# A change to a kernel

A Trainium2 kernel in raw Bass. Each change is traced through the code before it is run; then its result is given, and at the end why.

## The inputs

From the reference program:

~~~python
kernel_name = 'mk_prb_d2_jaxref_r8_9d579f'
~~~

The reference program's inputs, by name, type and shape:

~~~text
L0_attn_x: float32 [16, 512, 128]
L0_attn_ln1_g: float32 [128]
L0_attn_ln1_b: float32 [128]
L0_attn_Wq: float32 [128, 1024]
L0_attn_bq: float32 [1024]
L0_attn_Wk: float32 [128, 1024]
L0_attn_bk: float32 [1024]
L0_attn_Wv: float32 [128, 1024]
L0_attn_bv: float32 [1024]
L0_attn_Wg: float32 [128, 1024]
L0_attn_bg: float32 [1024]
L0_attn_decay_logit: float32 [16]
L0_attn_Wo: float32 [1024, 128]
L0_attn_bo: float32 [128]
L0_attn_ln2_g: float32 [128]
L0_attn_ln2_b: float32 [128]
L0_attn_W1: float32 [128, 512]
L0_attn_b1: float32 [512]
L0_attn_W2: float32 [512, 128]
L0_attn_b2: float32 [128]
L0_ffn_w1_w: float32 [512, 128]
L0_ffn_w1_s: float32 [512]
L0_ffn_w2_w: float32 [512, 128]
L0_ffn_w2_s: float32 [512]
L0_ffn_h1_w: float32 [512, 512]
L0_ffn_h1_s: float32 [512]
L0_ffn_h2_w: float32 [512, 512]
L0_ffn_h2_s: float32 [512]
L0_ffn_w3_w: float32 [128, 512]
L0_ffn_w3_s: float32 [128]
L1_attn_Wq: float32 [128, 128]
L1_attn_Wk: float32 [128, 128]
L1_attn_Wv: float32 [128, 256]
L1_attn_Wg: float32 [128, 256]
L1_attn_gk_w1: float32 [128, 16]
L1_attn_gk_w2: float32 [16, 128]
L1_attn_gk_b2: float32 [128]
L1_attn_g_norm_w: float32 [64]
L1_attn_Wo: float32 [256, 128]
L1_ffn_Wq: float32 [128, 128]
L1_ffn_bq: float32 [128]
L1_ffn_Wk: float32 [128, 128]
L1_ffn_bk: float32 [128]
L1_ffn_Wv: float32 [128, 128]
L1_ffn_bv: float32 [128]
L1_ffn_Wo: float32 [128, 128]
L1_ffn_bo: float32 [128]
L1_ffn_router_w: float32 [128, 1]
L1_ffn_router_b: float32 [1]
L1_ffn_W1: float32 [4, 128, 512]
L1_ffn_b1: float32 [4, 512]
L1_ffn_W2: float32 [4, 512, 128]
L1_ffn_b2: float32 [4, 128]
L1_ffn_ln1_g: float32 [128]
L1_ffn_ln1_b: float32 [128]
L1_ffn_ln2_g: float32 [128]
L1_ffn_ln2_b: float32 [128]
~~~

## The kernel

This version passes the check below. Parts that the changes do not touch are left out, as marked.

~~~python
from contextlib import ExitStack
import concourse.bass as bass
from concourse import mybir
P = 128
BATCH, SEQ = 16, 512
TILES = SEQ // P
EPS = 1e-5
BANK = 512
F32 = mybir.dt.float32
F32R = mybir.dt.float32r
I32 = mybir.dt.int32
ALU = mybir.AluOpType
# ... lines 13 to 16 left out
HID = 512 // P
# ... lines 18 to 30 left out
def prepare_weights(nc, name, raw_dram, split_hi, split_lo, chunks, bias_products=None, psum_bias=None, by_dim=(), base=0):
    widest = max(n for _, n, _ in chunks)
    with ExitStack() as ctx:
# ... lines 34 to 66 left out
        def _(dve):
            for i, (first, n, _) in enumerate(chunks):
                w = raw[i % 2][:, 0:n * P]
                at = slice((first - base) * P, (first - base + n) * P)
# ... lines 71 to 85 left out
PREP_ROUNDS, PREP_PER_ROUND = 3, 4
# ... lines 87 to 121 left out
    _, kind, i = step
    if kind in ("v", "k", "g", "q", "h1", "w1"):
# ... lines 124 to 127 left out
def layer0_sequences(nc, psum, w_hi, w_lo, w_plain, col, bias, half_bias, decay, rows, ident, s1_half, s12_half, minus_half, eps,
                     d_x, d_x1, d_g1, d_sorted, prep_chunks, table_parts):
    with ExitStack() as ctx:
        def sb(name, shape, dt=F32):
            return ctx.enter_context(nc.sbuf_tensor("a_" + name, shape, dt))
        S = {}
        def sems(*names):
            for n in names:
                S[n] = ctx.enter_context(nc.semaphore("a_" + n))
        def cut(t):
            return slice(t * P, (t + 1) * P)
# ... lines 139 to 149 left out
        x1 = sb("x1", [P, TILES, P])
# ... lines 151 to 157 left out
        xT_hi = sb("xT_hi", [P, SEQ], F32R)
# ... lines 159 to 169 left out
        gate_t = sb("gate_t", [P, 2, SEQ])
# ... lines 171 to 187 left out
        def bank(u):
            return psum[:, bank_of[u], :]
        sems("x_in", "xr_in", "x1_out", "g1_out", "pad_set", "pad_out", "prep_in", "prep_hi", "prep_lo", "prep_out", "table_out")
        sems("P_filled", "M_filled", "T_filled", "wo_done")
        sems("gate_t", "h0_hi", "v", "t", "g1", "hT_hi", "ga", "xT_hi", "yT_hi")
        sems("stats", "mv", "xn", "xT_lo", "yT_lo", "gate_w", "h0", "h0_lo", "kv", "scan", "u", "outs", "g1_lo", "x2", "stats2",
             "mv2", "hn", "hT_lo", "x1")
        sems("rs_step", "rs", "xnb", "xb2", "rs2_step", "rs2", "acc")
# ... lines 196 to 206 left out
        def chunk(n):
            src, dst, by_dim = prep_chunks[n]
# ... lines 209 to 219 left out
        def run(eng, rounds):
            for r in range(-1, 3):
                rounds(0, r, live(r))
            with eng.Fori(3, BATCH - 1) as b:
                rounds(b, 0, order)
            for r in range(BATCH - 1, BATCH + 2):
                rounds(0, r, live(r))
        @block.sync
        def _(sp):
            def rounds(base, add, now):
                def upto(stage, per, k):
                    return counted(base, per, (add + L_OF[stage]) * per + k)
# ... lines 232 to 234 left out
                for stage, kind, i in now:
                    if stage == "W":
                        if not isinstance(base, int):
# ... lines 238 to 252 stand in the diff
                        sp.wait_ge(S["xn"], upto(stage, 1, 0))
                        sp.dma_start(xin[:, :, :], seq(x_rows, stage)).then_inc(S["x_in"], 16)
                    elif kind == "xr_ld":
                        sp.wait_ge(S["acc"], upto(stage, 1, 0))
                        sp.dma_start(xr[:, :, :], seq(x_rows, stage)).then_inc(S["xr_in"], 16)
                    elif kind == "g1_st":
                        sp.wait_ge(S["g1_lo"], upto(stage, HID, HID))
                        for part, src in enumerate((g1_hi, g1_lo)):
                            sp.dma_start(seq(d_g1[part], stage), src[:, :, :].bitcast(F32)).then_inc(S["g1_out"], 16)
                    elif kind == "x1":
                        sp.wait_ge(S["x1"], upto(stage, 1, 1))
                        sp.dma_start(seq(x1_rows, stage), x1[:, :, :]).then_inc(S["x1_out"], 16)
# ... lines 265 to 268 left out
            sp.wait_ge(S["x1_out"], 16 * BATCH)
            sp.wait_ge(S["g1_out"], 32 * BATCH)
            sp.wait_ge(S["pad_out"], 16 * (BATCH + 1))
            sp.wait_ge(S["prep_out"], 16 * len(prep_chunks))
            sp.wait_ge(S["table_out"], 16 * len(table_parts))
        @block.tensor
        def _(pe):
            def rounds(base, add, now):
                looped = not isinstance(base, int)
                def upto(stage, per, k, back=0):
                    return counted(base, per, (add - back + L_OF[stage]) * per + k)
# ... lines 280 to 366 left out
                def upto(stage, per, k):
                    return counted(base, per, (add + L_OF[stage]) * per + k)
# ... lines 369 to 428 left out
                def upto(stage, per, k):
                    return counted(base, per, (add + L_OF[stage]) * per + k)
# ... lines 431 to 533 left out
                def upto(stage, per, k):
                    return counted(base, per, (add + L_OF[stage]) * per + k)
# ... lines 536 to 573 left out
def layer0_program(nc, d_x, d_split, d_plain, d_cols, d_rows, d_ident, d_x1, d_g1, d_sorted, prep_chunks, table_parts):
    with ExitStack() as ctx:
        def sb(name, shape, dt=F32):
            return ctx.enter_context(nc.sbuf_tensor("a_" + name, shape, dt))
        def sem(name):
            return ctx.enter_context(nc.semaphore("a_" + name))
# ... lines 580 to 597 left out
        with ExitStack() as c1:
            consts_in = c1.enter_context(nc.semaphore("a_consts_in"))
            consts_done = c1.enter_context(nc.semaphore("a_consts_done"))
            tanh_done = c1.enter_context(nc.semaphore("a_tanh_done"))
            block = c1.enter_context(nc.Block())
            @block.sync
            def _(sp):
                sp.dma_start(cols[:, :], d_cols).then_inc(consts_in, 16)
# ... lines 606 to 630 left out
        with ExitStack() as c2:
            bias_done = c2.enter_context(nc.semaphore("a_bias_done"))
# ... lines 633 to 641 left out
GH, GDK, GDV = 4, 32, 64
# ... lines 643 to 649 left out
B_GZ = B_W1
# ... lines 651 to 657 left out
B_AT = {n: sum(B_COLN[:i]) for i, n in enumerate(B_COLS)}
B_NCOL = sum(B_COLN)
R_BO, R_RW, R_G1, R_B1, R_G2, R_B2 = range(6)
SPLIT_ROWS = 3 * DH1
QK_ROWS = SPLIT_ROWS + 1
# ... lines 663 to 668 stand in the diff
    at = {p: [] for p in range(PAIRS)}
    def put(p, stage, kind, i=0):
        at[p].append((stage, kind, i))
    put(0, "C2", "xnb_ld")
    put(0, "B2", "mT", 1)
    put(0, "A1", "gz")
    put(1, "C2", "pv", STEPS - 1)
    put(1, "A1", "gzexp")
    put(2, "C2", "ao", HPG - 1)
    put(2, "A1", "gzln")
# ... lines 679 to 681 left out
    put(3, "A1", "vg", 0)
    put(3, "A1r", "r1_st")
    put(4, "C2", "aoT", HPG - 1)
    put(4, "A1", "gz2")
    put(4, "B2", "m_st", 1)
    put(5, "A1", "vg", 2)
    put(5, "A1", "x1r_ld")
    put(6, "C2", "aT")
    put(7, "A1", "eexp")
    put(8, "C2", "mwo")
    put(9, "A1", "gqk")
    put(10, "C2", "norm1")
    put(11, "A1", "mv")
    put(12, "A1", "kT")
    put(12, "A0", "front")
    put(13, "A1", "U")
    put(13, "C2", "xr")
    put(20, "C2", "keys", 0)
# ... lines 700 to 707 stand in the diff
    put(15, "A1", "A", 2)
    put(16, "A0", "xT")
    put(17, "A0", "xTlo")
# ... lines 711 to 714 left out
    put(18, "F", "x1p_ld")
# ... lines 716 to 718 left out
    put(20, "A1", "vcopy", 0)
    put(21, "A0", "Bld", 0)
    put(21, "F", "gelu")
    put(21, "A1", "tanh")
    put(21, "A1", "O", 0)
    put(21, "A1", "O", 1)
# ... lines 725 to 738 stand in the diff
    put(31, "A1", "r1b")
# ... lines 740 to 745 stand in the diff
    for p in range(PAIRS):
        order += [("C", "score", p), ("B", "max", p)]
        if p >= 3 and p % 2 and p != 23:
# ... lines 749 to 755 left out
        order += at[p]
    return order
ATTN_USES = {"xT": ["xT"], "gz": ["gz"], "gqk": ["gq", "gk"], "mqk": ["mq", "mk"], "kT": ["kT"], "U": ["U"],
             "gwo": ["gwo"], "mv": ["mv"], "aT": ["aT"], "mwo": ["mwo"], "rank": ["rank"]}
def ffn_uses(step):
    _, kind, i = step
    if kind == "h2" and i % 2 == 0:
        return [f"h2{i // 2}"]
    return ["w3"] if kind == "w3" and i == 0 else []
def all_uses(step):
    return attention_uses(step) + ffn_uses(step)
def attention_uses(step):
    _, kind, i = step
    if kind in ("vg", "A"):
        return [f"{kind}{i}", f"{kind}{i + 1}"]
    if kind in ("O", "oT", "mT", "aoT"):
        return [f"{kind}{i}"]
# ... lines 773 to 779 stand in the diff
        S = {}
        def sems(*names):
            for n in names:
                S[n] = ctx.enter_context(nc.semaphore("c_" + n))
        def w_block(w, i, n=1):
            return w[:, i * P:(i + n) * P]
        def cut(t):
            return slice(t * P, (t + 1) * P)
        x1 = sb("x1", [P, TILES, P])
        g1_hi = sb("g1_hi", [P, HID, SEQ], F32R)
        g1_lo = sb("g1_lo", [P, HID, SEQ], F32R)
        h2g = sb("h2g", [P, HID, SEQ])
# ... lines 792 to 800 left out
        xT_hi = sb("xT_hi", [P, SEQ], F32R)
        xT_lo = sb("xT_lo", [P, SEQ], F32R)
        qk_hi = sb("qk_hi", [P, 2, SEQ], F32R)
        qk_lo = sb("qk_lo", [P, 2, SEQ], F32R)
        z_log = sb("z_log", [P, SEQ])
# ... lines 806 to 809 left out
        e_both = sb("e_both", [P, 2, TILES, P])
# ... lines 811 to 815 left out
        kgT = sb("kgT", [P, TILES, P])
        v_sb = sb("v_sb", [P, TILES, GH * GDV])
        gate = sb("gate", [P, TILES, GH * GDV])
# ... lines 819 to 827 left out
        o_f = sb("o_f", [P, 2, SEQ])
        v_next = sb("v_next", [P, TILES, HEADS1, DH1])
# ... lines 830 to 853 left out
        slot = sb("slot", [P, TILES])
# ... lines 855 to 860 left out
        def bank(u):
            return psum[:, bank_of[u], :]
        sems("g1_in", "x1p_in", "x1_out", "xnb_out", "xnb_in", "x1r_in", "r1_out", "qk_st", "b_in0", "b_in1", "c_in0", "c_in1", "m_in0", "m_in1",
# ... lines 864 to 870 stand in the diff
        sems("rs_step0", "rs0", "rs_step1", "rs1", "xnb", "h_scale", "h_blk", "vcopy", "o_rms", "o_g", "xg", "xf", "xr", "r1b")
        FREE = {"xT": ("xT_lo", 1, 1), "gq": ("qkg", 2, 1), "gk": ("qkg", 2, 2), "gz": ("z_min", 1, 1),
                "mq": ("qk_lo", 2, 1), "mk": ("qk_lo", 2, 2), "kT": ("kgT", 1, 1), "U": ("states", TILES - 1, TILES - 1),
                "O0": ("o_ready", 2, 1), "O1": ("o_ready", 2, 2), "oT0": ("o_f", 2, 1), "oT1": ("o_f", 2, 2),
                "gwo": ("r1", 1, 1), "mv": ("v_next", 1, 1), "mT0": ("m_neg", 2, 1), "mT1": ("m_neg", 2, 2),
                "aT": ("attn_f", 1, 1), "mwo": ("x2", 1, 1), "rank": ("place", 1, 1)}
        FREE |= {f"vg{t}": ("gate_raw", TILES, t + 1) for t in range(TILES)}
        FREE |= {f"A{h}": ("a_ready", GH, h + 1) for h in range(GH)}
# ... lines 879 to 885 stand in the diff
        xnb_rows = d_xnb.rearrange("a (t p) d -> a p t d", p=P)
        r1_rows = d_r1.rearrange("a (t p) d -> a p t d", p=P)
        block = ctx.enter_context(nc.Block())
        def run(eng, rounds):
            for r in range(-4, 2):
                rounds(0, r, live(r))
            with eng.Fori(2, BATCH - 4) as b:
                rounds(b, 0, order)
            for r in range(BATCH - 4, BATCH + 1):
# ... lines 895 to 900 stand in the diff
                at = B_AT["bq"]
                for g in range(ROWG):
                    for j in range(HPG):
                        sp.dma_start(qk_bias[32 * g + j:32 * g + 32:HPG, :],
                                     d_cols[32 * g + DH1 * j:32 * g + DH1 * j + DH1, at:at + 2]).then_inc(b_loaded, 16)
            def rows_of_ones():
                sp.wait_ge(S["ones_set"], 1)
                for j in range(HPG):
                    for t in range(TILES):
# ... lines 910 to 915 stand in the diff
                def upto(stage, per, k):
                    return counted(base, per, (add + OUT_OF[stage]) * per + k)
# ... lines 918 to 925 left out
                for stage, kind, i in now:
                    if kind == "g1_ld":
                        last = uses["F"].index(f"h2{HID - 1}") + 1
                        sp.wait_ge(S["F_filled"], upto(stage, len(uses["F"]), last - len(uses["F"])))
                        for part, dst in enumerate((g1_hi, g1_lo)):
                            sp.dma_start(dst[:, :, :].bitcast(F32), seq(d_g1[part], stage)).then_inc(S["g1_in"], 16)
                    elif kind == "x1p_ld":
                        sp.wait_ge(S["x1_out"], upto(stage, 16, 0))
                        sp.dma_start(x1[:, :, :], seq(x1_rows, stage)).then_inc(S["x1p_in"], 16)
                    elif kind == "x1":
                        sp.wait_ge(S["x1"], upto(stage, 1, 1))
                        sp.dma_start(seq(full_rows, stage), x1[:, :, :]).then_inc(S["x1_out"], 16)
# ... lines 938 to 986 left out
            sp.wait_ge(S["r1_out"], 16 * BATCH)
        @block.tensor
        def _(pe):
            def rounds(base, add, now):
                looped = not isinstance(base, int)
                def upto(stage, per, k, back=0):
                    return counted(base, per, (add - back + OUT_OF[stage]) * per + k)
# ... lines 994 to 1007 left out
                def product(out, w, x_hi, x_lo):
                    hi, lo = w_block(w_hi, w), w_block(w_lo, w)
# ... lines 1010 to 1012 left out
                def turned(out, w, width, t):
                    hi, lo = w_block(w_hi, w, width // P), w_block(w_lo, w, width // P)
                    nc.tensor.matmul(out, xT_hi[:, cut(t)], hi, start=True, stop=False)
                    nc.tensor.matmul(out, xT_hi[:, cut(t)], lo, start=False, stop=False)
                    return nc.tensor.matmul(out, xT_lo[:, cut(t)], hi, start=False, stop=True)
                for stage, kind, i in now:
                    filled = S.get(stage + "_filled")
                    if kind == "warm" and not looped:
                        if add > 0:
                            pe.wait_ge(S["x1"], BATCH)
                        for n in range(WARM):
# ... lines 1024 to 1029 stand in the diff
                            take(f"h2{c}")
                        for k in (i % 2 * 2, i % 2 * 2 + 1):
                            hi, lo = w_block(f_hi, HID * c + k), w_block(f_lo, HID * c + k)
# ... lines 1033 to 1035 left out
                        if i % 2:
                            mm.then_inc(filled, 1)
                    elif kind == "w3":
# ... lines 1039 to 1049 stand in the diff
                        take("xT")
                        for t in range(TILES):
                            mm = nc.tensor.transpose(bank("xT")[:, cut(t)], xn[:, t, :], ident[:, :])
                        mm.then_inc(filled, 1)
                    elif kind in ("gz", "gqk", "mqk"):
                        if kind == "mqk":
                            if not looped:
                                pe.wait_ge(b_loaded, 16 * (2 + ROWG * HPG))
                            pe.wait_ge(S["xT_hi"], upto(stage, 1, 1))
                            pe.wait_ge(S["xT_lo"], upto(stage, 1, 1))
                        for u, w in {"gz": (("gz", B_GZ),), "gqk": (("gq", B_GQ), ("gk", B_GK)),
                                     "mqk": (("mq", B_MQ), ("mk", B_MK))}[kind]:
                            take(u)
                            product(bank(u), w, xT_hi[:, :], xT_lo[:, :]).then_inc(filled, 1)
# ... lines 1064 to 1078 left out
                    elif kind == "U":
                        pe.wait_ge(S["kgT"], upto(stage, 1, 1))
                        pe.wait_ge(S["v_ready"], upto(stage, TILES, TILES))
# ... lines 1082 to 1098 left out
                    elif kind == "O":
# ... lines 1100 to 1104 left out
                        for t in (2 * i, 2 * i + 1):
                            at = (t % 2) * GH * GDV
# ... lines 1107 to 1121 left out
                    elif kind == "gwo":
                        pe.wait_ge(S["o_f"], upto(stage, 2, 2))
# ... lines 1124 to 1137 left out
                    elif kind == "max":
# ... lines 1139 to 1141 left out
                        j, t, g2 = i // 8, i // 2 % TILES, 1 - i % 2
# ... lines 1143 to 1152 left out
                    elif kind == "score":
# ... lines 1154 to 1159 left out
                        j, kb, g2 = i // 8, i // 2 % TILES, i % 2
# ... lines 1161 to 1176 left out
                    elif kind == "aoT":
                        pe.wait_ge(S["ao_ready"], upto(stage, HPG, i + 1))
                        take(f"aoT{i}")
                        for t in range(TILES):
                            mm = nc.tensor.transpose(bank(f"aoT{i}")[:, cut(t)], ao_sb[:, i % 2, cut(t)], ident[:, :])
                        mm.then_inc(filled, 1)
                    elif kind == "aT":
                        pe.wait_ge(S["attn"], upto(stage, HPG, HPG))
                        take("aT")
                        for t in range(TILES):
                            mm = nc.tensor.transpose(bank("aT")[:, cut(t)], attn[:, t, :], ident[:, :])
                        mm.then_inc(filled, 1)
                    elif kind == "mwo":
                        pe.wait_ge(S["attn_f"], upto(stage, 1, 1))
                        take("mwo")
                        for t in range(TILES):
# ... lines 1193 to 1199 stand in the diff
            def rounds(base, add, now):
                def upto(stage, per, k):
                    return counted(base, per, (add + OUT_OF[stage]) * per + k)
# ... lines 1203 to 1205 left out
                for stage, kind, i in now:
                    if kind == "h2" and i % 2:
                        c = i // 2
                        turn_on(f"h2{c}")
                        nc.scalar.copy(h2g[:, c, :], bank(f"h2{c}")).then_inc(S["g2_raw"], 1)
                    elif kind == "gelu":
                        act.wait_ge(S["g2_raw"], upto(stage, HID, HID))
                        for c in range(HID):
                            nc.scalar.activation(h2g[:, c, :], h2g[:, c, :], ACT.Gelu, scale=f_scale[:, c:c + 1]).then_inc(S["g2"], 1)
                    elif kind == "tanh":
                        act.wait_ge(S["gate_raw"], upto(stage, TILES, TILES))
                        act.wait_ge(S["qkg"], upto(stage, 2, 2))
                        act.wait_ge(S["states"], upto(stage, TILES - 1, TILES - 1))
                        nc.scalar.activation(e_both[:, :, :, :].rearrange("p w t d -> p (w t d)"),
                                             gate[:, :, :].rearrange("p t d -> p (t d)"), ACT.Tanh, scale=0.5).then_inc(S["gate_t"], 1)
                        act.preload_act_table_set("natural_log_exp_and_others")
                    elif kind == "xT":
                        act.wait_ge(S["A1_filled"], upto(stage, len(uses["A1"]), uses["A1"].index("mv") + 1 - len(uses["A1"])))
                        turn_on("xT")
                        nc.scalar.copy(xT_hi[:, :], bank("xT")).then_inc(S["xT_hi"], 1)
                    elif kind == "gz":
                        turn_on("gz")
                        act.wait_ge(S["logsig"], upto(stage, 1, 0))
                        nc.scalar.activation(z_log[:, :], bank("gz"), ACT.Abs, bias=col("gk_b2")).then_inc(S["z_abs"], 1)
                    elif kind == "gzexp":
                        act.wait_ge(S["z_abs"], upto(stage, 1, 1))
                        nc.scalar.activation(z_log[:, :], z_log[:, :], ACT.Exp, scale=-1.0).then_inc(S["z_exp"], 1)
                    elif kind == "gzln":
                        act.wait_ge(S["z_exp"], upto(stage, 1, 1))
                        nc.scalar.activation(z_log[:, :], z_log[:, :], ACT.Ln, bias=1.0).then_inc(S["z_log"], 1)
                    elif kind == "vg":
                        for t in (i, i + 1):
                            turn_on(f"vg{t}")
                            nc.scalar.copy(v_sb[:, t, :], bank(f"vg{t}")[:, 0:GH * GDV]).then_inc(S["v_ready"], 1)
                            act.wait_ge(S["o_g"], upto(stage, 1, 0))
                            nc.scalar.copy(gate[:, t, :], bank(f"vg{t}")[:, GH * GDV:]).then_inc(S["gate_raw"], 1)
                    elif kind == "eexp":
                        act.wait_ge(S["mid"], upto(stage, 1, 1))
                        act.wait_ge(S["h_blk"], upto(stage, 1, 0))
                        act.wait_ge(S["gate"], upto(stage, 1, 0))
# ... lines 1246 to 1248 left out
                        nc.scalar.activation(e_last[:, :], cum[:, :, P - 1], ACT.Exp, scale=1.0 / 16).then_inc(S["e_ready"], 1)
                    elif kind == "mqk":
                        if isinstance(base, int):
                            act.wait_ge(b_loaded, 16 * (2 + ROWG * HPG))
                        act.wait_ge(S["qk_st"], upto(stage, 384, 0))
                        for w, u in enumerate(("mq", "mk")):
                            turn_on(u)
                            nc.scalar.activation(qk_hi[:, w, :], bank(u), ACT.Identity,
                                                 bias=qk_bias[:, w:w + 1]).then_inc(S["qk_hi"], 1)
                    elif kind == "kT":
                        turn_on("kT")
                        nc.scalar.copy(kgT[:, :, :], bank("kT").rearrange("p (t d) -> p t d", t=TILES)).then_inc(S["kgT"], 1)
                    elif kind == "osquare":
                        act.wait_ge(S["o_ready"], upto(stage, 2, i + 1))
                        act.wait_ge(S["A1_filled"], upto(stage, len(uses["A1"]), uses["A1"].index("oT1") + 1 - len(uses["A1"])))
                        nc.scalar.activation(o_n[:, 2 * i:2 * i + 2, :], o_sb[:, 2 * i:2 * i + 2, :], ACT.Square).then_inc(S["o_square"], 1)
                    elif kind == "oT":
                        turn_on(f"oT{i}")
                        nc.scalar.copy(o_f[:, i, :], bank(f"oT{i}")).then_inc(S["o_f"], 1)
# ... lines 1268 to 1293 left out
        def _(dve):
# ... lines 1295 to 1306 left out
            def rounds(base, add, now):
                def upto(stage, per, k):
                    return counted(base, per, (add + OUT_OF[stage]) * per + k)
# ... lines 1310 to 1327 left out
                for stage, kind, i in now:
                    if kind == "x1":
                        turn_on("w3")
                        dve.wait_ge(S["x1p_in"], upto(stage, 16, 16))
                        nc.vector.tensor_tensor(x1[:, :, :], bank("w3").rearrange("p (t d) -> p t d", t=TILES), x1[:, :, :],
                                                ALU.add).then_inc(S["x1"], 1)
                    elif kind == "front":
                        dve.wait_ge(S["x1"], upto(stage, 1, 1))
                        norm_stats(stage, 0, x1)
                    elif kind == "front2":
                        dve.wait_ge(S["xnb"], upto(stage, 1, 0))
                        norm_scale(stage, 0, x1, xn).then_inc(S["xn"], 1)
                    elif kind == "xTlo":
                        dve.wait_ge(S["xT_hi"], upto(stage, 1, 1))
                        nc.vector.tensor_tensor(xT_lo[:, :], bank("xT"), xT_hi[:, :].bitcast(F32),
                                                ALU.subtract).then_inc(S["xT_lo"], 1)
                    elif kind == "gz":
                        dve.wait_ge(S["z_abs"], upto(stage, 1, 1))
                        nc.vector.tensor_scalar(logsig[:, :], bank("gz"), col("gk_b2"), 0.0, ALU.add, ALU.min).then_inc(S["z_min"], 1)
                    elif kind == "gz2":
                        dve.wait_ge(S["z_log"], upto(stage, 1, 1))
                        dve.wait_ge(S["z_min"], upto(stage, 1, 1))
                        nc.vector.tensor_tensor(logsig[:, :], logsig[:, :], z_log[:, :], ALU.subtract).then_inc(S["logsig"], 1)
                        dve.wait_ge(S["logsig"], upto(stage, 1, 1))
                        dve.wait_ge(S["e_ready"], upto(stage, 1, 0))
                        for t in range(TILES):
                            ins = nc.vector.tensor_tensor_scan(cum[:, t, :], ones_row[:, :], logsig[:, t * P:(t + 1) * P], 0.0,
                                                               ALU.mult, ALU.add)
                        ins.then_inc(S["cum"], 1)
# ... lines 1357 to 1367 stand in the diff
                        nc.vector.scalar_tensor_tensor(out=qg[:, :], in0=bank("gq"), scalar=GDK ** -0.5,
                                                       in1=e_up[:, :, :].rearrange("p t d -> p (t d)"), op0=ALU.mult,
                                                       op1=ALU.mult).then_inc(S["qkg"], 1)
                        nc.vector.tensor_tensor(kg[:, :], bank("gk"), e_down[:, :, :].rearrange("p t d -> p (t d)"),
                                                ALU.mult).then_inc(S["qkg"], 1)
                    elif kind == "mqklo":
                        if isinstance(base, int):
                            dve.wait_ge(b_loaded, 16 * (2 + ROWG * HPG))
                        for w, u in enumerate(("mq", "mk")):
                            dve.wait_ge(S["qk_hi"], upto(stage, 2, w + 1))
                            nc.vector.scalar_tensor_tensor(out=qk_lo[:, w, :], in0=bank(u), scalar=qk_bias[:, w:w + 1],
                                                           in1=qk_hi[:, w, :].bitcast(F32), op0=ALU.add,
# ... lines 1380 to 1399 left out
                    elif kind == "ocopy":
                        turn_on(f"O{i}")
                        nc.vector.tensor_copy(o_sb[:, 2 * i:2 * i + 2, :],
                                              bank(f"O{i}").rearrange("p (t d) -> p t d", t=2)).then_inc(S["o_ready"], 1)
                    elif kind == "O2":
                        dve.wait_ge(S["o_square"], upto(stage, 2, 2))
# ... lines 1406 to 1420 left out
                    elif kind == "max":
                        j, t, g2 = i // 8, i // 2 % TILES, 1 - i % 2
                        dve.wait_ge(S["max_filled"], upto(stage, PAIRS, i + 1))
                        at = 8 * (j // 2) + 4 * g2 + j % 2
# ... lines 1425 to 1445 left out
                    elif kind == "keys":
# ... lines 1447 to 1455 left out
                        at = 2 + 5 * (i - 1)
# ... lines 1457 to 1463 left out
                        dve.wait_ge(S["keys"], upto(stage, 12, at + 2))
                        nc.vector.tensor_tensor(keys[:, up, :], keys[:, f, :], keys[:, src, :], ALU.is_gt).then_inc(S["keys"], 1)
                        dve.wait_ge(S["keys"], upto(stage, 12, at + 3))
# ... lines 1467 to 1483 left out
                    elif kind == "slot":
# ... lines 1485 to 1492 left out
                        nc.vector.tensor_reduce(slot[:, :], spot[:, :, :].rearrange("p e t -> p t e"), AX.X, ALU.add).then_inc(S["slot"], 1)
                        dve.wait_ge(S["slot"], upto(stage, 2, 1))
                        nc.vector.tensor_copy(slot_i[:, :], slot[:, :]).then_inc(S["slot"], 1)
            run(dve, rounds)
        @block.gpsimd
        def _(pool):
            pool.wait_ge(S["set"], 11)
            def rounds(base, add, now):
                def upto(stage, per, k):
                    return counted(base, per, (add + OUT_OF[stage]) * per + k)
# ... lines 1503 to 1510 left out
                for stage, kind, i in now:
# ... lines 1512 to 1518 left out
                    elif kind == "U":
                        pool.wait_ge(S["e_ready"], upto(stage, 1, 1))
# ... lines 1521 to 1529 left out
                    elif kind == "vcopy":
                        pool.wait_ge(S["v_next"], upto(stage, 1, 1))
                        pool.wait_ge(S["pv_done"], upto(stage, STEPS, 8 * i - 8))
                        h = slice(8 * i, 8 * i + 8)
# ... lines 1534 to 1539 stand in the diff
                    elif kind == "O3":
                        pool.wait_ge(S["o_n"], upto(stage, 1, 1))
                        pool.wait_ge(S["gate"], upto(stage, 1, 1))
                        nc.gpsimd.tensor_tensor(o_n[:, :, :], o_n[:, :, :], gate[:, :, :], ALU.mult).then_inc(S["o_g"], 1)
# ... lines 1544 to 1556 left out
                    elif kind == "scatter":
                        pool.wait_ge(S["r1_back"], upto(stage, 16, 16))
                        pool.wait_ge(S["number"], upto(stage, 1, 1))
                        pool.wait_ge(S["slot"], upto(stage, 2, 2))
# ... lines 1561 to 1565 left out
            pool.wait_ge(S["sorted"], 16 * TILES * BATCH)
# ... lines 1567 to 1571 left out
def experts(nc, psum, ident, rows, minus_half, eps, place, place0, d_sorted, d_table, d_out):
    with ExitStack() as ctx:
        def sb(name, shape, dt=F32):
            return ctx.enter_context(nc.sbuf_tensor("d_" + name, shape, dt))
        S = {}
        def sems(*names):
            for n in names:
                S[n] = ctx.enter_context(nc.semaphore("d_" + n))
        def cut(t):
            return slice(t * P, (t + 1) * P)
# ... lines 1582 to 1826 left out
def layer1(nc, d_x1, d_split, d_plain, d_cols, d_rows, d_ident, d_causal, d_gk, d_b2, d_qk, d_mrow, d_out):
    d_stack = nc.dram_tensor("stack_scratch", (BATCH, 2, P, HPG, SEQ), F32, kind="Internal").ap()
    d_g1 = nc.dram_tensor("g1_scratch", (2, BATCH, P, HID, SEQ), F32, kind="Internal").ap()
    d_f = nc.dram_tensor("f_split_scratch", (P, 2, HID * HID * P), F32, kind="Internal").ap()
    d_b = nc.dram_tensor("b_split_scratch", (P, 2, B_GZ * P), F32, kind="Internal").ap()
# ... lines 1832 to 1836 left out
    layer0_program(nc, *(HANDED[n] for n in ("x", "split", "plain", "cols", "rows", "ident", "x1")), d_g1, d_sorted,
                   prepared(d_split, d_f, d_b, d_table), plain_parts(d_plain, d_cols, d_b2, d_table))
    clear_released(nc)
    with ExitStack() as ctx:
        def sb(name, shape, dt=F32):
            return ctx.enter_context(nc.sbuf_tensor("b_" + name, shape, dt))
# ... lines 1843 to 1852 left out
        place = sb("place", [P, EXPERTS])
        token0 = sb("token0", [P, TILES])
        bo_row = sb("bo_row", [P, P])
        minus_half = sb("minus_half", [P, HEADS1])
        eps = sb("eps", [P, TILES])
        psum = ctx.enter_context(nc.psum_tensor("b_psum", [P, 8, BANK], F32))
        f_loaded = ctx.enter_context(nc.semaphore("b_f_loaded"))
        b_loaded = ctx.enter_context(nc.semaphore("b_b_loaded"))
        c2 = ctx.enter_context(ExitStack())
        f_hi = c2.enter_context(nc.sbuf_tensor("b_f_hi", [P, HID * HID * P], F32R))
        f_lo = c2.enter_context(nc.sbuf_tensor("b_f_lo", [P, HID * HID * P], F32R))
        f_w3 = c2.enter_context(nc.sbuf_tensor("b_f_w3", [P, HID * P], F32))
        f_scale = c2.enter_context(nc.sbuf_tensor("b_f_scale", [P, HID], F32))
        def col(name, i=0):
            return cols[:, B_AT[name] + i:B_AT[name] + i + 1]
        def w_block(w, i, n=1):
            return w[:, i * P:(i + n) * P]
        with ExitStack() as c1:
# ... lines 1871 to 1875 left out
            w3_in = c1.enter_context(nc.semaphore("b_w3_in"))
            ins_done = c1.enter_context(nc.semaphore("b_consts_in"))
            set_done = c1.enter_context(nc.semaphore("b_set_done"))
            wide_done = c1.enter_context(nc.semaphore("b_wide_done"))
            mm_done = c1.enter_context(nc.semaphore("b_mm_done"))
            fold_done = c1.enter_context(nc.semaphore("b_fold_done"))
            block = c1.enter_context(nc.Block())
            @block.sync
            def _(sp):
                for dst, src in ((cols[:, :], d_cols), (rows[:, :, :], d_rows), (ident[:, :], d_ident),
                                 (causal[:, :], d_causal), (gk[:, :, :], d_gk),
                                 (w_plain[:, :], d_plain[:, D_MWO * P:])):
                    sp.dma_start(dst, src).then_inc(ins_done, 16)
# ... lines 1889 to 1896 stand in the diff
            def _(dve):
                nc.vector.memset(minus_half[:, :], -0.5).then_inc(set_done, 1)
# ... lines 1899 to 1908 left out
                for k in range(GH * GDV // P):
                    w = w_block(w_plain, B_GWO + k)
                    nc.vector.tensor_scalar(w, w, col("g_norm", k), 0.5, ALU.mult, ALU.mult).then_inc(set_done, 1)
                dve.wait_ge(w3_in, 48)
                for k in range(HID):
                    nc.vector.tensor_tensor(w_block(f_w3, k), w_block(f_w3, k), w3_row[:, :], ALU.mult).then_inc(set_done, 1)
# ... lines 1915 to 1920 left out
                nc.vector.tensor_copy(w_block(w_hi, B_GZ), gz[:, :]).then_inc(fold_done, 1)
                dve.wait_ge(fold_done, 2)
                nc.vector.tensor_tensor(w_block(w_lo, B_GZ), gz[:, :], w_block(w_hi, B_GZ).bitcast(F32),
                                        ALU.subtract).then_inc(fold_done, 1)
            @block.tensor
            def _(pe):
                pe.wait_ge(wide_done, 2)
                nc.tensor.matmul(psum[:, 2, 0:1], causal[:, :], one[:, :], start=True, stop=True).then_inc(mm_done, 1)
                nc.tensor.matmul(psum[:, 0, 0:P], bv_wide[:, :], w_block(w_plain, B_MWO), start=True, stop=True).then_inc(mm_done, 1)
# ... lines 1930 to 1936 stand in the diff
    import numpy as np
    import concourse.bacc as _bacc
# ... lines 1939 to 1977 left out
    x1 = nc.dram_tensor("x1_scratch", (BATCH, SEQ, P), F32, kind="Internal").ap()
# ... lines 1979 to 1986 left out
~~~

## The check

Each version is built for the chip and then run in the instruction-level simulator with its race detector on. The run must end, and the outputs must be finite and agree with the reference within bounds. A version can fail by a data race, a semaphore race, a deadlock, NaN or inf, wrong values, a read of memory that it has not written, or a refusal by the build. The simulator fills memory that was never written with NaN and refuses most reads of bytes that still belong to an earlier tile.

## Change 1, to the kernel above

~~~diff
--- before.py
+++ after.py
@@ -238,15 +238,16 @@
                             continue
                         n = PREP_PER_ROUND * add + i
                         src, dst, _, _, _, width = chunk(n)
-                        if n == PREP_PER_ROUND and kind == "prep_ld":
-                            for d, plain in table_parts:
-                                sp.dma_start(d, plain).then_inc(S["table_out"], 16)
                         if kind == "prep_ld":
                             sp.wait_ge(S["prep_lo"], n)
                             sp.dma_start(prep_raw[:, 0:width], src).then_inc(S["prep_in"], 16)
                         elif kind == "prep_st":
                             sp.wait_ge(S["prep_lo"], n + 1)
                             sp.dma_start(dst, prep[:, :, 0:width].bitcast(F32)).then_inc(S["prep_out"], 16)
+                            if n >= len(prep_chunks) - len(table_parts) // 2:
+                                at = 2 * (n - len(prep_chunks) + len(table_parts) // 2)
+                                for d, plain in table_parts[at:at + 2]:
+                                    sp.dma_start(d, plain).then_inc(S["table_out"], 16)
                     elif kind == "pad":
                         sp.dma_start(seq(pad_rows, stage), pad[:, :, :].to_broadcast([P, CAP // SEQ, PAY])).then_inc(S["pad_out"], 16)
                     elif kind == "x_ld":
@@ -663,6 +664,7 @@
 WARM, WARM_AT = 5, range(0, 32, 2)
 OUT_OF = {"F0": 4, "F": 3, "A0": 2, "A1": 1, "B": 1, "B2": 0, "C": 0, "A1r": 0, "C2": -1}
 H2_AT = (2, 6, 7, 10, 13, 15, 17, 19)
+W3_AT = (23, 25, 27, 30)
 STEPS = TILES * HPG
 PAIRS = 2 * STEPS
 def attention_order():
@@ -700,8 +702,8 @@
     put(21, "C2", "keys", 1)
     put(21, "C2", "keys", 2)
     put(21, "C2", "ahead")
-    put(25, "C2", "rank")
-    put(26, "C2", "slot")
+    put(30, "C2", "rank")
+    put(31, "C2", "slot")
     put(9, "C2", "r1_ld")
     put(14, "A1", "A", 0)
     put(14, "A0", "front2")
@@ -725,14 +727,11 @@
     put(22, "F0", "g1_ld")
     put(21, "A1", "ocopy", 0)
     put(21, "A1", "ocopy", 1)
-    put(24, "A1", "osquare", 0)
-    put(24, "A1", "osquare", 1)
-    put(24, "A1", "gate")
+    put(23, "A1", "osquare", 0)
+    put(23, "A1", "osquare", 1)
+    put(23, "A1", "gate")
     put(24, "A1", "O2")
-    put(24, "F", "w3", 0)
     put(25, "A1", "O3")
-    put(26, "F", "w3", 1)
-    put(27, "F", "x1")
     put(28, "A1", "oT", 0)
     put(29, "A1", "oT", 1)
     put(31, "A1", "gwo")
@@ -740,6 +739,9 @@
     put(31, "C2", "scatter")
     for n, p in enumerate(H2_AT):
         put(p, "F", "h2", n)
+    for t, p in enumerate(W3_AT):
+        put(p, "F", "w3", t)
+    put(31, "F", "x1")
     for p in WARM_AT:
         put(p, "idle", "warm")
     order = []
@@ -773,7 +775,7 @@
     return ATTN_USES.get(kind, [])
 def attention(nc, psum, w_hi, w_lo, w_plain, col, qk_bias, ident, causal, bo_row, rows, minus_half, eps,
               f_hi, f_lo, f_w3, f_scale, expert_id, place, token0, d_x1, d_g1, d_full, d_stack, d_xnb, d_r1, d_sorted,
-              f_loaded, b_loaded, d_b, d_cols):
+              f_loaded, b_loaded, d_f, d_b, d_cols):
     with ExitStack() as ctx:
         def sb(name, shape, dt=F32):
             return ctx.enter_context(nc.sbuf_tensor("c_" + name, shape, dt))
@@ -864,7 +866,7 @@
              "ones_in", "r1_back", "sorted")
         sems("set", "ones_set")
         sems("F_filled", "A0_filled", "A1_filled", "B_filled", "B2_filled", "C_filled", "C2_filled", "score_filled", "max_filled", "pv_done")
-        sems("g2_raw", "g2", "xT_hi", "qk_hi", "z_abs", "z_exp", "z_log", "e_ready", "v_ready", "gate_raw", "gate_t", "kgT", "o_square", "o_ready", "o_f", "v_next",
+        sems("g2_raw", "g2", "xT_hi", "qk_hi", "z_abs", "z_exp", "z_log", "e_ready", "v_ready", "gate_raw", "gate_t", "gate_g", "kgT", "o_square", "o_ready", "o_f", "v_next",
              "m_neg", "exp", "ao_ready", "attn_f")
         sems("x1", "stats0", "mv0", "xn", "xT_lo", "qk_lo", "z_min", "logsig", "cum", "mid", "qkg", "gate", "u_tmp", "states", "a_ready", "number", "keys", "mask", "ahead", "spot", "slot", "place",
              "o_ms", "o_n", "r1", "row_max", "den", "attn", "x2", "stats1", "mv1", "xh")
@@ -879,7 +881,7 @@
         FREE |= {f"h2{c}": ("g2_raw", HID, c + 1) for c in range(HID)} | {"w3": ("x1", 1, 1)}
         FREE |= {f"aoT{j}": ("attn", HPG, j + 1) for j in range(HPG)}
         def live(r):
-            few = r in (-2, -1) or BATCH - 3 <= r < BATCH
+            few = r == -1 or BATCH - 3 <= r < BATCH
             return [step for step in order if (few if step[0] == "idle" else 0 <= r + OUT_OF[step[0]] < BATCH)]
         x1_rows = d_x1.rearrange("a (t p) d -> a p t d", p=P)
         full_rows = d_full.rearrange("a (t p) d -> a p t d", p=P)
@@ -895,6 +897,11 @@
                 rounds(0, r, live(r))
         @block.sync
         def _(sp):
+            def dense_weights():
+                for c in range(HID):
+                    at = slice(HID * c * P, (HID * c + HID) * P)
+                    for part, dst in enumerate((f_hi, f_lo)):
+                        sp.dma_start(dst[:, at].bitcast(F32), d_f[:, part, at]).then_inc(f_loaded, 16)
             def rest_of_weights():
                 for part, dst in enumerate((w_hi, w_lo)):
                     sp.dma_start(dst[:, 0:B_GZ * P].bitcast(F32), d_b[:, part, :]).then_inc(b_loaded, 16)
@@ -910,6 +917,7 @@
                         sp.dma_start(ck[SPLIT_ROWS:P:32, j, cut(t)].bitcast(F32), ones_row[0:ROWG, :]).then_inc(S["ones_in"], 16)
             def rounds(base, add, now):
                 if isinstance(base, int) and add == -3:
+                    dense_weights()
                     rest_of_weights()
                 if isinstance(base, int) and add == -2:
                     rows_of_ones()
@@ -1024,6 +1032,8 @@
                             nc.tensor.matmul(psum[:, FFN[0] if add > 0 else PV, :], w_block(f_hi, n), f_hi[:, 0:BANK], start=True, stop=True)
                     elif kind == "h2":
                         c = i // 2
+                        if not looped and add == -3:
+                            pe.wait_ge(f_loaded, 32 * (c + 1))
                         if i == 0:
                             pe.wait_ge(S["g1_in"], upto(stage, 32, 32))
                         if i % 2 == 0:
@@ -1039,11 +1049,10 @@
                         if i == 0:
                             pe.wait_ge(S["g2"], upto(stage, HID, HID))
                             take("w3")
-                        for t in (2 * i, 2 * i + 1):
-                            for k in range(HID):
-                                mm = nc.tensor.matmul(bank("w3")[:, cut(t)], h2g[:, k, cut(t)], w_block(f_w3, k),
-                                                      start=(k == 0), stop=(k == HID - 1))
-                        if i:
+                        for k in range(HID):
+                            mm = nc.tensor.matmul(bank("w3")[:, cut(i)], h2g[:, k, cut(i)], w_block(f_w3, k),
+                                                  start=(k == 0), stop=(k == HID - 1))
+                        if i == TILES - 1:
                             mm.then_inc(filled, 1)
                     elif kind == "xT":
                         pe.wait_ge(S["xn"], upto(stage, 1, 1))
@@ -1193,7 +1202,6 @@
                             mm = nc.tensor.matmul(bank("mwo")[:, cut(t)], attn_f[:, cut(t)], w_block(w_plain, B_MWO),
                                                   start=True, stop=True)
                         mm.then_inc(filled, 1)
-            pe.wait_ge(f_loaded, 32)
             run(pe, rounds)
         @block.scalar
         def _(act):
@@ -1357,11 +1365,6 @@
                         dve.wait_ge(S["cum"], upto(stage, 1, 1))
                         nc.vector.tensor_tensor(mid[:, :, :], cum[:, :, :], cum[:, :, P // 2 - 1:P // 2].to_broadcast([P, TILES, P]),
                                                 ALU.subtract).then_inc(S["mid"], 1)
-                    elif kind == "gate":
-                        dve.wait_ge(S["gate_t"], upto(stage, 1, 1))
-                        g = gate[:, :, :].rearrange("p t d -> p (t d)")
-                        nc.vector.scalar_tensor_tensor(out=g, in0=e_both[:, :, :, :].rearrange("p w t d -> p (w t d)"), scalar=1.0,
-                                                       in1=g, op0=ALU.add, op1=ALU.mult).then_inc(S["gate"], 1)
                     elif kind == "gqk":
                         dve.wait_ge(S["e_ready"], upto(stage, 1, 1))
                         turn_on("gk")
@@ -1534,6 +1537,13 @@
                         one = ones_row[:, 0:8 * DH1].rearrange("p (h d) -> p h d", d=DH1)
                         nc.gpsimd.tensor_tensor(v_aug[:, :, h, 0:DH1], v_next[:, :, h, :],
                                                 one.unsqueeze(1).to_broadcast([P, TILES, 8, DH1]), ALU.mult).then_inc(S["vcopy"], 1)
+                    elif kind == "gate":
+                        pool.wait_ge(S["gate_t"], upto(stage, 1, 1))
+                        g = gate[:, :, :].rearrange("p t d -> p (t d)")
+                        t = e_both[:, :, :, :].rearrange("p w t d -> p (w t d)")
+                        nc.gpsimd.tensor_tensor(t, t, g, ALU.mult).then_inc(S["gate_g"], 1)
+                        pool.wait_ge(S["gate_g"], upto(stage, 1, 1))
+                        nc.gpsimd.tensor_tensor(g, t, g, ALU.add).then_inc(S["gate"], 1)
                     elif kind == "O2":
                         pool.wait_ge(S["o_ms"], upto(stage, 2, 2))
                         nc.gpsimd.tensor_tensor(o_ms[:, 2, :], o_ms[:, 1, :], minus_half[:, :], ALU.pow).then_inc(S["o_rms"], 1)
@@ -1889,8 +1899,6 @@
                 for dst, src in ((f_w3[:, :], HANDED["plain"][:, A_W3 * P:]), (w3_row[:, :], HANDED["rows"][:, 2, :]),
                                  (f_scale[:, :], HANDED["cols"][:, A_AT["h2s"]:A_AT["h2s"] + HID])):
                     sp.dma_start(dst, src).then_inc(w3_in, 16)
-                for part, dst in enumerate((f_hi, f_lo)):
-                    sp.dma_start(dst[:, :].bitcast(F32), d_f[:, part, :]).then_inc(f_loaded, 16)
                 sp.wait_ge(ins_done, 6 * 16)
                 sp.wait_ge(w3_in, 48)
             @block.vector
@@ -1930,7 +1938,7 @@
                 nc.tensor.matmul(psum[:, 1, 0:P], gk[:, 0, :], gk[:, 1, :], start=True, stop=True).then_inc(mm_done, 1)
         attention(nc, psum, w_hi, w_lo, w_plain, col, qk_bias, ident, causal, bo_row, rows, minus_half, eps,
                   f_hi, f_lo, f_w3, f_scale, expert_id, place, token0, d_x1, d_g1, d_full, d_stack, d_xnb, d_r1, d_sorted,
-                  f_loaded, b_loaded, d_b, d_cols)
+                  f_loaded, b_loaded, d_f, d_b, d_cols)
         c2.close()
         experts(nc, psum, ident, rows, minus_half, eps, place, place0, d_sorted, d_table, d_out)
 def kernel(**inputs):
~~~

### Trace

1. The hunks, in the diff's order.
- Layer 0 `block.sync`: the `table_parts` DMAs move from the `prep_ld` of chunk 4 to the last `prep_st` steps, two per step; semaphore `table_out`.
- `W3_AT = (23, 25, 27, 30)`: `w3` becomes four steps, with `x1` at 31. `rank` moves to 30 and `slot` to 31. `osquare` and `gate` move to 23.
- `attention` gains the argument `d_f`. Semaphore `gate_g` is added. `live` drops warm steps at r = -2.
- `dense_weights()` issues eight DMAs into `f_hi` and `f_lo`, all on `f_loaded`, in round -3.
- PE `h2` waits `32 * (c + 1)` on `f_loaded`. The wait of 32 before `run` goes, as do the two whole-tensor loads in `layer1`.
- `gate` leaves VectorE as one instruction and becomes two on GpSimd, over `e_both` and `gate`.

2. Table DMAs. With L chunks and T parts, the first eligible n is L - T//2, where `at` = 0. The last is n = L-1, where `at` = 2*(T//2) - 2. Every part is issued if T is even, and `table_out` then reaches 16*T for the closing wait. An odd T would leave one part out, but the builder of `table_parts` is left out, so no verdict rests on it. Both old and new placements finish before the block ends through `sp.wait_ge(S["table_out"], 16 * len(table_parts))`.

3. `w3`. Trips i = 0..3 each write `bank("w3")[:, cut(i)]` with k = 0..3 and `start=(k == 0)`. Does a later start damage an earlier group? The groups are not interleaved: group i has its final sum before group i+1 starts. The Trainium skill's PSUM page states that the starting flag clears written-bits and not data. Columns 0..127, 128..255 and so on are disjoint. `take("w3")` occurs at i = 0 only, and the `filled` increment at i = 3 only, so the count per round remains one. `ffn_uses` lists `w3` for i = 0, which agrees. MATMULs complete in program order, so the single increment covers all four tiles.

4. `x1` at 31. `put(31, "F", "x1")` follows the last `w3` at 30, and SP reaches its `x1` store in the same place. The next `front` is at p = 12 of the following round and waits `S["x1"]`. `x1p_ld` at 18 precedes the add at 31, which waits `x1p_in`. The bank is released by `"w3": ("x1", 1, 1)`, and the next F use is `h2` at p = 2. No inversion appears in these lines.

5. `rank` and `slot`. `rank` at 30 precedes `slot` at 31. `slot` is put into `at[31]` before `scatter`, whose GpSimd code waits `S["slot"]` for 2. The producer therefore precedes the consumer in the schedule. Which bank `rank` shares is left out.

6. `gate` on GpSimd. Shapes: `e_both` is 2*4*128 = 1024 elements per partition and `gate` is 4*256 = 1024. Both are SBUF float32, legal for GpSimd. The first instruction gives tanh*g in `e_both`, the second tanh*g + g, which equals (tanh + 1)*g as before. Can the second read early? `pool.wait_ge(S["gate_g"], upto(stage, 1, 1))` stands between them, so it cannot. ACT's next writer of `e_both` waits `S["gate"]` of the previous batch in `eexp`; the next `vg` copy into `gate` waits `S["o_g"]`, raised by `O3` after its own wait on `gate`. VectorE's reads of the exponentials end before `tanh`, which waits `qkg` 2 and `states` `TILES - 1`. `gate_t` comes from ACT at p = 21, before p = 23. These reads and writes are ordered.

7. `osquare` at 23 follows `ocopy` at 21, waits `o_ready`, and waits for `oT1` of the previous batch before overwriting `o_n`. `O2` still waits `o_square` 2. This closes.

8. Warm steps. At r = -1 PE reads `f_hi` blocks 0..4 and columns 0..511. PE passed `f_loaded` 128 at r = -3 with c = 3, when all eight loads had finished. At r = 13..15, `x1` is waited to 16; F's last round is r = 12, so the count is reachable. Dropping r = -2 removes reads only.

9. The removed initial wait. Stage F first runs when r + 3 = 0, so r = -3, and `not looped and add == -3` matches that round. `dense_weights()` runs on SP at that round's start. `d_f` was stored in layer 0, which waits `prep_out` in full. `w_block(f_hi, HID * c + k)` covers blocks 4c..4c+3, the same columns as `at = slice(HID * c * P, (HID * c + HID) * P)`. Addresses and the final count, 8*16 = 128, agree.

10. Do the intermediate waits name the right loads? SP issues, without any wait between: hi0, lo0, hi1, lo1, hi2, lo2, hi3, lo3, each `.then_inc(f_loaded, 16)`. PE at c = 0 waits 32, at c = 1 waits 64, at c = 2 waits 96, at c = 3 waits 128. SP does not wait for PE between chunks, so all eight may be in flight when PE waits for 32.
- The Trainium skill's DMA page says a DMA runs on up to 16 engines that finish independently, each posting its own increment, and that completion is not FIFO per issuing engine.
- The same page warns that when DMAs in flight share one semaphore, a threshold can pass before the earlier one has landed because a later one's engines fill the count. Example: hi0 16, lo0 12 and hi1 4 gives 32, with four engines' share of lo0 still outstanding.
- PE then reads `w_block(f_lo, k)` while lo0 is writing it.

11. Could something else order them? The `g1_in` wait concerns another semaphore and earlier loads. `rest_of_weights` follows the eight and uses `b_loaded`. The only other count on `f_loaded` is the total 128, at c = 3, which is unambiguous. The thresholds 32, 64 and 96 are not. Two contrasts in the printed code: `b_loaded` is waited only at its full total `16 * (2 + ROWG * HPG)`, and the `g1_in` wait of 32 covers both loads of its batch. The removed arrangement had two DMAs and a wait of 32, again the total. So the earlier form was sound and the new one is not.

12. Weighing. The GpSimd `gate`, the `w3` split and the warm steps close on their waits. The `f_loaded` waits at c = 0..2 can be met by increments of different DMAs. This is present in the first trips of round -3, before any later effect. The hazard also implies a possible data race on `f_hi`/`f_lo`, but the ambiguous wait comes first. Values might come out right under in-order completion in a simulator, yet a race detector that treats DMA completions as unordered would refuse. The forecast is a semaphore race on `f_loaded`, with a smaller chance that the same queue is treated as ordered and the version passes.

Verdict before the run: it fails with a semaphore race (chance of passing: 24 in 100).

### Result

The version failed with a semaphore race.

~~~text
SemaphoreRace: PE (I-4934) waits for semaphore $160 b_f_loaded >= 32, which can be met by SP (I-4012) (incremented it to 16), SP (I-4013) (incremented it to 32) and also by SP (I-4018) (incremented it to 112), SP (I-4019) (incremented it to 128): on hardware the wait may pass after either.
~~~

## Trying a fix

Step 10 of the trace found this fault. PE I-4934 is the `h2` wait for 32 on `b_f_loaded`; SP I-4012 and I-4013 are the first pair, I-4018 and I-4019 the last. The repair makes SP wait for `32 * c` before pair c.

~~~diff
--- before.py
+++ after.py
@@ -900,4 +900,6 @@
             def dense_weights():
                 for c in range(HID):
+                    if c:
+                        sp.wait_ge(f_loaded, 32 * c)
                     at = slice(HID * c * P, (HID * c + HID) * P)
                     for part, dst in enumerate((f_hi, f_lo)):
~~~

Pair c is now issued only after all `32 * c` earlier increments have arrived, so each PE threshold of 32, 64, 96 or 128 has only its own prefix to count, and every later increment is ordered after that prefix. The SP waits depend on DMAs alone and close no cycle. The final count stays 128 and no semaphore or memory is added. The remaining risk is a fault hidden behind the first, likeliest around the moved `rank`, whose bank is left out. Chance of passing: 84 in 100.

The patched version passed the check.

The run confirms that the three waits cure the race; the patched version was not run on a chip. They add more order than needed: the pairs are no longer in flight together, and SP reaches `rest_of_weights()` and its other steps of that round only after three pairs have landed. The `rank` risk in the forecast was a guess at left-out lines, and the run showed no fault there. No run tested a hunk alone.

## Why change 1 failed

The deciding rule comes from the DMA page of the Trainium skill: completion is not FIFO per issuing engine, and DMAs in flight that share one semaphore can fill each other's count. Before the change, PE waited for the full total of two DMAs, which leaves nothing to confuse. On a chip, PE could read `f_hi` or `f_lo` blocks that have not landed; the skill page reports stale data observed in that situation on trn2. No chip run of this kernel was made.

The trace in hindsight. The forecast was right. Step 10 decided it, and its example 16 + 12 + 4 = 32 is sound. Step 11 rightly keeps 128 apart, as the full total. Step 8 is loose where it says that dropping r = -2 removes reads only: the dropped warm matmuls also write the bank `psum[:, PV, :]`.

The result settles the doubt in step 12: the checker does not take the completion increments of these same-queue DMAs as ordered. The data race that step 12 adds has the same cause, and the patched version does not show it: each pair is issued after the earlier increments have arrived, so an increment that a PE wait did not count is ordered after those that it counted. Step 2 (`table_parts` even) and step 5 (the bank of `rank`) rested on left-out lines; the patched version keeps both placements and passes.

To carry over. When a load that was waited at its full total is split into pieces waited one at a time, check whether the pieces are in flight together on one semaphore; if so, every threshold below the total can be met by the wrong piece.
